# A change to a kernel

A Trainium2 kernel in raw Bass. Each change is traced through the code before it is run; then its result is given, and at the end why.

## The inputs

From the reference program:

~~~python
kernel_name = 'mk_prb_d1_jaxref_r8_79e585'
~~~

The reference program's inputs, by name, type and shape:

~~~text
L0_attn_X: float32 [2, 1024, 128]
L0_attn_Wq: float32 [16, 128, 128]
L0_attn_bq: float32 [16, 128]
L0_attn_Wk: float32 [16, 128, 128]
L0_attn_bk: float32 [16, 128]
L0_attn_Wv: float32 [16, 128, 64]
L0_attn_bv: float32 [16, 64]
L0_attn_Wo: float32 [1024, 128]
L0_attn_bo: float32 [128]
L0_attn_gamma: float32 [128]
L0_attn_beta: float32 [128]
L0_attn_lam: float32 []
L0_ffn_alpha: float32 []
L0_ffn_w_gate: float32 [128, 8]
L0_ffn_b_gate: float32 [8]
L0_ffn_W1m: float32 [128, 512]
L0_ffn_b1m: float32 [512]
L0_ffn_W2m: float32 [512, 128]
L0_ffn_b2m: float32 [128]
L0_ffn_W1e: float32 [8, 128, 512]
L0_ffn_b1e: float32 [8, 512]
L0_ffn_W2e: float32 [8, 512, 128]
L0_ffn_b2e: float32 [8, 128]
~~~

## The kernel

This version passes the check below. Parts that the changes do not touch are left out, as marked.

~~~python
from contextlib import ExitStack
import concourse.bass as bass
from concourse import mybir
F32 = mybir.dt.float32
F32R = mybir.dt.float32r
U32 = mybir.dt.uint32
ALU = mybir.AluOpType
ACT = mybir.ActivationFunctionType
AX = mybir.AxisListType
P = 128
B, S, E = 2, 1024, 128
H, D = 16, 64
TOK = B * S
NT = TOK // P
TB = S // P
IT = B * H
STEPS = IT * TB
QB = 4
KC = S // P
HID, NEXP, TOPK = 512, 8, 2
HC = HID // P
SETS = 1 + B * TOPK
LAG = 3
BANK = 512
UNITS = B * (1 + TOPK) * HC
SET_MAIN = 5 + B
SET_STEPS = SET_MAIN + 1 + 2 * (SETS - 1) + B + 2 * B + (SETS - 1)
COEF_AT, BIAS_AT, SUM_AT, ADD_AT = 148, (149, 150, 153, 154), (156, 157), (161, 164, 169, 172)
W2_AT = (177, 178, 180, 181, 185, 186, 188, 189)
OUT_LAG = 4
SQRT_AT = 5
BODY = 2 * TB
PROJ_AT = (2, 6)
SPLIT_W_AT = 7
W_COLS = 5 * D
NW = 2
LN_EPS = 1e-5
OUT_SCALE = 0.2
QK_SCALE = 0.125
def build(nc, X, Wq, bq, Wk, bk, Wv, bv, Wo, bo, gamma, beta, lam,
          alpha, w_gate, b_gate, W1m, b1m, W2m, b2m, W1e, b1e, W2e, b2e, out):
    v_scratch = nc.dram_tensor("v_scratch", (NT, P, H * D), F32, kind="Internal").ap()
    w_scratch = nc.dram_tensor("w_scratch", (2 * H, P, W_COLS), F32, kind="Internal").ap()
    gate_scratch = nc.dram_tensor("gate_scratch", (1, B * TOPK), F32, kind="Internal").ap()
    with ExitStack() as ctx:
        def sb(name, cols, dt=F32):
            return ctx.enter_context(nc.sbuf_tensor(name, [P, cols], dt))
        def sem(name):
            return ctx.enter_context(nc.semaphore(name))
        x_all = sb("x_all", NT * E)
        x3 = x_all[:, :].rearrange("p (t e) -> p t e", e=E)
        xT_hi = sb("xT_hi", TOK, F32R)
        xT_lo = sb("xT_lo", TOK, F32R)
# ... lines 54 to 82 left out
        mean_tok = small[:, 100:102]
# ... lines 84 to 96 left out
        l_inv = small[:, 176:176 + 32]
        wg = small[:, 208:216]
        lam_in = small[:, 216:217]
        al_in = small[:, 217:218]
# ... lines 101 to 104 left out
        vh4 = v_h[:, :].rearrange("p (n c d) -> p n c d", n=2, c=KC)
        bv_bc = o_t[:, :]
        wv_raw = w1_raw[:, 0:H * D]
        wv_hi, wv_lo = k_hi[:, S:S + H * D], k_lo[:, S:S + H * D]
        v_st = pt[:, :].rearrange("p (t n) -> p t n", t=TB)
        w1_hi, w1_lo = ([t[i // 2][:, i % 2 * HID:(i % 2 + 1) * HID] for i in range(SETS)]
                        for t in ((q_hi, qx_hi, k_hi), (q_lo, qx_lo, k_lo)))
        hidden = [pt[:, i * S:(i + 1) * S] for i in range(4)]
        y_sq = pt[:, 4 * S:6 * S].rearrange("p (t e) -> p t e", e=E)
        w1r3 = w1_raw[:, :].rearrange("p (s n) -> p s n", s=SETS)
        w24 = w2[:, :].rearrange("p (s c e) -> p s c e", s=SETS, c=HC)
        ps = ctx.enter_context(nc.psum_tensor("ps", [P, 8 * BANK], F32))
        slot = [ps[:, i * S:(i + 1) * S] for i in range(3)]
        pt_ps = ps[:, 6 * BANK:7 * BANK]
        o_ps = ps[:, 7 * BANK:8 * BANK]
        x_loaded = [sem(f"x_loaded{i}") for i in range(3)]
        small_loaded, bias_loaded, rows_loaded = sem("small_loaded"), sem("bias_loaded"), sem("rows_loaded")
        wv_loaded, wo_loaded, experts_loaded = sem("wv_loaded"), sem("wo_loaded"), sem("experts_loaded")
        main_loaded = sem("main_loaded")
        id_ready, ln_step, sqrt_done = sem("id_ready"), sem("ln_step"), sem("sqrt_done")
        xn_ready, xt_ps, xt_hi, xt_lo = sem("xn_ready"), sem("xt_ps"), sem("xt_hi"), sem("xt_lo")
        wv_split, v_mm, v_evac = sem("wv_split"), sem("v_mm"), sem("v_evac")
        v_stored = [sem(f"v_stored{i}") for i in range(TB)]
        route, route_mm, route_act = sem("route"), sem("route_mm"), sem("route_act")
        gates_out, gates_in, set_step = sem("gates_out"), sem("gates_in"), sem("set_step")
        bias_table, bias_ready = sem("bias_table"), sem("bias_ready")
        w_loaded, w_ready = [[sem(f"{what}{i}") for i in range(NW)] for what in ("w_loaded", "w_ready")]
        w_split, w_stored, proj_mm = sem("w_split"), sem("w_stored"), sem("proj_mm")
        hi_done, lo_done, q_crossed = sem("hi_done"), sem("lo_done"), sem("q_crossed")
        v_loaded = [sem(f"v_loaded{i}") for i in range(2)]
        s_ready, max_done, exp_done = sem("s_ready"), sem("max_done"), sem("exp_done")
        recip_done = sem("recip_done")
        scaled, mix_done = sem("scaled"), sem("mix_done")
        pt_ready, pt_evac = sem("pt_ready"), sem("pt_evac")
        pv_done, o_evac, y_mm, y_evac = sem("pv_done"), sem("o_evac"), sem("y_mm"), sem("y_evac")
        w1_split, h_mm = sem("w1_split"), sem("h_mm")
        h_done, out_mm, f_out = sem("h_done"), sem("out_mm"), sem("f_out")
        y_started, lny, lny_sqrt = sem("y_started"), sem("lny"), sem("lny_sqrt")
        stored = sem("stored")
        def after(eng, s, count):
            if not isinstance(count, int) or count > 0:
                eng.wait_ge(s, count)
        def now(g, k, lag=0):
            return not isinstance(g, int) or 0 <= g * BODY + k - lag < STEPS
        def attention(eng, step, lag, beside=None):
            for k in range(BODY):
                step(0, k)
            with eng.Fori(1, STEPS // BODY - 1) as g:
                for k in range(BODY):
                    step(g, k)
            for k in range(BODY):
                step(STEPS // BODY - 1, k)
            for k in range(lag):
                step(STEPS // BODY, k)
                if beside:
                    beside(k)
        TILES = []
        for k in range(BODY):
            TILES += [(k, 0), (k, 1)] + [(k, "proj")] * (k % TB in PROJ_AT)
        SLOT = {tile: n % 3 for n, tile in enumerate(TILES)}
        assert len(TILES) % 3 == 0
        def slot_free(g, tile):
            n = TILES.index(tile) - 3
            g, (k, what) = (g, TILES[n]) if n >= 0 else (g - 1, TILES[n])
            if isinstance(g, int) and (g < 0 or (what == "proj" and not now(g, k, -TB))):
                return None
            if what == "proj":
                return lo_done, 2 * (2 * g + k // TB) + 3 + PROJ_AT.index(k % TB)
            return exp_done, 2 * (g * BODY + k) + what + 1
        def xt_bank(i):
            bank = (6, 7, 2, 3)[i]
            return ps[:, bank * BANK:(bank + 1) * BANK]
        def raw_w(n, c0, c1):
            return wqk_raw[:, n % 2 * W_COLS + c0:n % 2 * W_COLS + c1]
        def w_of(part, n):
            return part[:, n % NW * W_COLS:(n % NW + 1) * W_COLS]
        block = ctx.enter_context(nc.Block())
        @block.sync
        def _(sp):
            xv = X.rearrange("b (t p) e -> p (b t) e", p=P)
            half_b = TB // 2
            for part in range(2):
                t = slice(part * half_b, (part + 1) * half_b)
                sp.dma_start(x3[:, t, :], xv[:, t, :]).then_inc(x_loaded[part], 16)
            sp.dma_start(x3[:, TB:NT, :], xv[:, TB:NT, :]).then_inc(x_loaded[2], 16)
            sp.dma_start(wv_raw.rearrange("p (h d) -> p h d", h=H), Wv.rearrange("h e d -> e h d"))\
                .then_inc(wv_loaded, 16)
            sp.dma_start(bv_bc, bv.rearrange("h d -> (h d)").partition_broadcast(P)).then_inc(rows_loaded, 16)
            for i, v in enumerate((gamma, beta, bo)):
                sp.dma_start(gb_bc[:, i * E:(i + 1) * E], v.partition_broadcast(P)).then_inc(rows_loaded, 16)
            for half in range(2):
                sp.dma_start(wo3[half * D:(half + 1) * D, :, :], Wo.rearrange("(h d) e -> d h e", d=D))\
                    .then_inc(wo_loaded, 16)
            def load_set(s_, w1, b1, w2_, b2, loaded):
                sp.dma_start(w1r3[:, s_, :], w1).then_inc(loaded, 16)
                sp.dma_start(w24[:, s_, :, :], w2_.rearrange("(c p) e -> p c e", p=P)).then_inc(loaded, 16)
                sp.dma_start(b1_col[:, s_ * HC:(s_ + 1) * HC], b1).then_inc(loaded, 16)
                sp.dma_start(b2_bc[:, s_ * E:(s_ + 1) * E], b2.partition_broadcast(P)).then_inc(loaded, 16)
            sp.wait_ge(wv_split, 2)
            load_set(0, W1m, b1m, W2m, b2m, main_loaded)
            def cross_q(par):
                cols = slice(par * S, (par + 1) * S)
                for part, crossed in ((q_hi, qx_hi), (q_lo, qx_lo)):
                    for half in range(2):
                        sp.dma_start(crossed[half * D:(half + 1) * D, cols].bitcast(F32),
                                     part[(1 - half) * D:(2 - half) * D, cols].bitcast(F32)).then_inc(q_crossed, 16)
            def load_v(b, h, par):
                sp.dma_start(v_h[:, par * KC * D:(par + 1) * KC * D].rearrange("p (c d) -> p c d", d=D),
                             v_scratch.rearrange("(b c) p (h d) -> b h p c d", b=B, d=D)
                             [bass.ds(b, 1), bass.ds(h, 1), :, :, :].rearrange("o u p c d -> (o u p) c d"))\
                    .then_inc(v_loaded[par], 16)
            def load_w(n):
                after(sp, w_ready[n % NW], 32 * (n // NW))
                for col, src, cols in ((0, Wk, P), (P, Wk, D), (P + D, Wq, P)):
                    sp.dma_start(raw_w(n, col, col + cols), src[n, :, 0:cols]).then_inc(w_loaded[n % NW], 16)
            def store_w(n):
                sp.wait_ge(w_ready[n % NW], 32 * (n // NW + 1))
                for i, part in enumerate((wqk_hi, wqk_lo)):
                    sp.dma_start(w_scratch[2 * n + i, :, :], w_of(part, n).bitcast(F32)).then_inc(w_stored, 16)
            def reload_w(n):
                for i, part in enumerate((wqk_hi, wqk_lo)):
                    sp.dma_start(w_of(part, n).bitcast(F32), w_scratch[2 * (n - H) + i, :, :]).then_inc(w_ready[n % NW], 16)
            sp.wait_ge(lo_done, 1)
            cross_q(0)
            load_w(1)
            for i in range(NT):
                sp.wait_ge(v_evac, 2 * i + 2)
                sp.dma_start(v_scratch[i, :, :], v_st[:, i % TB, :]).then_inc(v_stored[i % TB], 16)
                if i % 2 and i // 2 < NW:
                    store_w(i // 2)
                    load_w(i // 2 + 2)
            sp.wait_ge(route, 14)
            sp.dma_start(gate_scratch.rearrange("o (b k) -> (o b) k", b=B), gate_w).then_inc(gates_out, 16)
            for b in range(B):
                for c in range(TOPK):
                    e = sp.value_load(top_idx[b:b + 1, c:c + 1], min_val=0, max_val=NEXP - 1)
                    load_set(1 + TOPK * b + c, W1e[bass.ds(e, 1), :, :].rearrange("o a n -> (o a) n"),
                             b1e[bass.ds(e, 1), :, :].rearrange("o p c -> (o p) c"),
                             W2e[bass.ds(e, 1), :, :].rearrange("o n e -> (o n) e"),
                             b2e[bass.ds(e, 1), :].rearrange("o n -> (o n)"), experts_loaded)
            sp.wait_ge(gates_out, 16)
            sp.dma_start(gates, gate_scratch.rearrange("o n -> (o n)").partition_broadcast(P))\
                .then_inc(gates_in, 16)
            for v in v_stored:
                sp.wait_ge(v, 16 * B)
            load_v(0, 0, 0)
            def prepare(n):
                par = n % 2
                sp.wait_ge(lo_done, 2 * n + 1)
                cross_q(par)
                after(sp, pv_done, 2 * n - 2)
                load_v(n // H, n % H, par)
                if NW <= n + NW - 1 < H:
# ... lines 258 to 266 left out
            ov = out.rearrange("b (t p) e -> p (b t) e", p=P)
            for i in range(NT // 4):
                sp.wait_ge(f_out, i + 1)
                sp.dma_start(ov[:, 4 * i:4 * i + 4, :], y3[:, 4 * i:4 * i + 4, :]).then_inc(stored, 16)
            sp.wait_ge(stored, 16 * NT // 4)
        @block.gpsimd
        def _(pool):
            pool.memset(ident[:, :], 0.0).then_inc(id_ready, 1)
            pool.wait_ge(id_ready, 1)
            pool.affine_select(out=ident[:, :], in_=ident[:, :], compare_op=ALU.not_equal, fill=1.0,
                               base=0, pattern=[[-1, P]], channel_multiplier=1).then_inc(id_ready, 1)
            pool.dma_start(wg, w_gate).then_inc(small_loaded, 16)
            pool.dma_start(bg_bc, b_gate.partition_broadcast(B)).then_inc(small_loaded, 16)
            pool.dma_start(lam_in, lam.partition_broadcast(P)).then_inc(small_loaded, 16)
            pool.dma_start(al_in, alpha.partition_broadcast(P)).then_inc(small_loaded, 16)
            pool.memset(one, 1.0).then_inc(id_ready, 1)
            pool.memset(eighth, QK_SCALE).then_inc(id_ready, 1)
            def split_w(n):
                hi, lo = w_of(wqk_hi, n), w_of(wqk_lo, n)
                pool.wait_ge(w_loaded[n % NW], 48 * (n // NW + 1))
                pool.tensor_scalar(raw_w(n, 3 * D, W_COLS), raw_w(n, 3 * D, W_COLS), eighth, one, ALU.mult, ALU.mult)\
                    .then_inc(w_split, 1)
                after(pool, proj_mm, 2 * (n - NW) + 2)
                pool.wait_ge(w_split, 2 * n + 1)
                pool.tensor_scalar(hi, raw_w(n, 0, W_COLS), one, one, ALU.mult, ALU.mult)\
                    .then_inc(w_split, 1)
                pool.wait_ge(w_split, 2 * n + 2)
                pool.tensor_tensor(lo, raw_w(n, 0, W_COLS), hi.bitcast(F32), ALU.subtract).then_inc(w_ready[n % NW], 32)
            def start_y():
                pool.wait_ge(rows_loaded, 64)
                pool.tensor_copy(y3, gb_bc[:, 2 * E:3 * E].unsqueeze(1).to_broadcast([P, NT, E]))\
                    .then_inc(y_started, 1)
            bias = b2_bc[:, :].rearrange("p (s e) -> p s e", s=SETS)
            def set_main():
                pool.wait_ge(route, 14)
                pool.tensor_copy(coef[:, 0:1], a_mix).then_inc(set_step, 1)
                pool.tensor_scalar(gb_bc[:, 0:2 * E], gb_bc[:, 0:2 * E], OUT_SCALE, None, ALU.mult)\
                    .then_inc(set_step, 1)
                pool.wait_ge(main_loaded, 64)
                pool.wait_ge(set_step, 1)
                pool.tensor_scalar(bias[:, 0, :], bias[:, 0, :], coef[:, 0:1], one, ALU.mult, ALU.mult).then_inc(set_step, 1)
                pool.tensor_scalar(w2[:, 0:HC * E], w2[:, 0:HC * E], coef[:, 0:1], one, ALU.mult, ALU.mult)\
                    .then_inc(set_step, 1)
                pool.wait_ge(set_step, 3)
                pool.tensor_tensor(bias[:, 0, :], bias[:, 0, :], gb_bc[:, E:2 * E], ALU.add).then_inc(set_step, 1)
                pool.wait_ge(set_step, 5)
                pool.wait_ge(xn_ready, 2 * B)
                for b in range(B):
                    add_row(bias[:, 0, :], b * TB, (b + 1) * TB)
            def add_row(row, t0, t1):
                xb = x3[:, t0:t1, :]
                pool.tensor_tensor(xb, xb, row.unsqueeze(1).to_broadcast([P, t1 - t0, E]), ALU.add)\
                    .then_inc(set_step, 1)
            def set_expert(n):
                if n == COEF_AT:
                    pool.wait_ge(gates_in, 16)
                    pool.wait_ge(experts_loaded, 64 * (SETS - 1))
                    pool.wait_ge(route, 14)
                    pool.tensor_scalar(coef[:, 1:SETS], gates, a_rest, None, ALU.mult).then_inc(set_step, 1)
                if n in BIAS_AT:
# ... lines 327 to 330 left out
                if n in SUM_AT:
                    first = 1 + TOPK * SUM_AT.index(n)
                    pool.wait_ge(set_step, SET_MAIN + SETS)
                    pool.tensor_tensor(bias[:, first, :], bias[:, first, :], bias[:, first + 1, :], ALU.add)\
                        .then_inc(set_step, 1)
                if n in ADD_AT:
# ... lines 337 to 339 left out
                if n in W2_AT:
                    part = W2_AT.index(n)
                    cols = slice((2 + part) * HC * E // 2, (3 + part) * HC * E // 2)
                    s_ = 1 + part // 2
                    pool.tensor_scalar(w2[:, cols], w2[:, cols], coef[:, s_:s_ + 1], one, ALU.mult, ALU.mult)\
                        .then_inc(set_step, 1)
            pool.wait_ge(id_ready, 4)
            pool.wait_ge(w_loaded[0], 48)
            pool.tensor_scalar(raw_w(0, 3 * D, W_COLS), raw_w(0, 3 * D, W_COLS), eighth, one, ALU.mult, ALU.mult)\
                .then_inc(w_split, 1)
            pool.wait_ge(w_split, 2)
            pool.tensor_tensor(w_of(wqk_lo, 0), raw_w(0, 0, W_COLS), w_of(wqk_hi, 0).bitcast(F32), ALU.subtract)\
                .then_inc(w_ready[0], 32)
            pool.wait_ge(wv_split, 1)
            pool.tensor_tensor(wv_lo, wv_raw, wv_hi.bitcast(F32), ALU.subtract).then_inc(wv_split, 1)
            start_y()
            for n in range(1, NW):
                split_w(n)
            set_main()
            def step(g, k):
                n, km = g * BODY + k, (k - 1) % BODY
                if now(g, k, 1):
                    e1 = p_mix[:, km % 4 * S:(km % 4 + 1) * S]
                    e2 = e2_buf[:, km % 4 * S:(km % 4 + 1) * S]
                    pool.wait_ge(recip_done, 2 * n)
                    pool.tensor_scalar(e2, e2, l_inv[:, 2 * km + 1:2 * km + 2], l1_neg[:, km % 4:km % 4 + 1],
                                       ALU.mult, ALU.mult).then_inc(scaled, 1)
                    pool.wait_ge(scaled, n)
                    pool.tensor_tensor(e1, e1, e2, ALU.add).then_inc(mix_done, 1)
                if k % TB == SPLIT_W_AT and g * 2 + k // TB + NW < H:
                    split_w(g * 2 + k // TB + NW)
                set_expert(n)
                s_ = k - TB - 1
                if isinstance(g, int) and g == STEPS // BODY - 1 and 0 <= s_ < SETS:
                    pool.wait_ge(s_ready, 2 * TB * (IT - 1))
                    pool.tensor_scalar(w1_hi[s_], w1r3[:, s_, :], one, one, ALU.mult, ALU.mult)\
                        .then_inc(w1_split, 1)
                    pool.wait_ge(w1_split, 2 * s_ + 1)
                    pool.tensor_tensor(w1_lo[s_], w1r3[:, s_, :], w1_hi[s_].bitcast(F32), ALU.subtract)\
                        .then_inc(w1_split, 1)
# ... lines 380 to 382 left out
        def _(pe):
            pe.wait_ge(id_ready, 2)
            def turn_x(b):
                for i in range(b * TB, (b + 1) * TB):
                    if i % 4 == 0:
                        pe.wait_ge(xn_ready, i // 4 + 1)
                    mm = pe.transpose(xt_bank(i // 4)[:, i % 4 * P:(i % 4 + 1) * P], p_mix[:, i * E:(i + 1) * E],
                                      ident[:, :])
                    if i % 4 == 3:
                        mm.then_inc(xt_ps, 1)
            def proj(n, par, w_count, w, into):
                t0 = n // H * S
                pe.wait_ge(w_ready[par], w_count)
                for j, (wt, a) in enumerate(((wqk_hi, xT_hi), (wqk_lo, xT_hi), (wqk_hi, xT_lo))):
                    for half in range(2):
                        if isinstance(n, int) and n == 0 and j != 1:
                            pe.wait_ge((xt_hi, xt_hi, xt_lo)[j], half + 1)
                        col = par * W_COLS + (half * D if w else 3 * D)
                        mm = pe.matmul(into[:, half * BANK:(half + 1) * BANK], wt[:, col:col + P],
                                       a[:, bass.ds(t0 + half * BANK, BANK)], start=j == 0, stop=j == 2)
                mm.then_inc(proj_mm, 1)
            turn_x(0)
            proj(0, 0, 32, 0, slot[0])
            proj(0, 0, 32, 1, slot[2])
            turn_x(1)
            pe.wait_ge(wv_split, 2)
            for i in range(NT):
                for hv in range(2):
                    u = 2 * i + hv
                    bank = 4 + (u + 2) % 4
                    if u == 2:
                        pe.wait_ge(lo_done, 2)
                    if u % 8 == 0:
                        pe.wait_ge(xt_lo, i // 4 + 1)
                    if u == 14:
                        pe.wait_ge(route, 2)
                        pe.wait_ge(small_loaded, 64)
                        pe.matmul(ps[0:B, 2 * BANK:2 * BANK + NEXP], mean_tok, wg, start=True, stop=True)\
                            .then_inc(route_mm, 1)
                    after(pe, v_evac, u - 3)
                    for j, (a, w) in enumerate(((xT_hi, wv_hi), (xT_lo, wv_hi), (xT_hi, wv_lo))):
                        mm = pe.matmul(ps[:, bank * BANK:(bank + 1) * BANK], a[:, i * P:(i + 1) * P],
                                       w[:, hv * BANK:(hv + 1) * BANK], start=j == 0, stop=j == 2)
                    mm.then_inc(v_mm, 1)
            pe.wait_ge(v_evac, 2 * NT)
            def open_scores(g, k, s):
                free = slot_free(g, (k, s))
                if free:
                    pe.wait_ge(*free)
            def product(g, k, s, t, half):
                a, ax, b = ((q_hi, qx_hi, k_hi), (q_lo, qx_lo, k_hi), (q_hi, qx_hi, k_lo))[t]
                q0, k0 = k // TB * S + (k % TB) * P, k // TB * S
                r = (s + half) % 2
                rows = slice(r * D, (r + 1) * D)
                return pe.matmul(slot[SLOT[k, s]][:, half * BANK:(half + 1) * BANK],
                                 (ax if half else a)[rows, q0:q0 + P],
                                 b[rows, k0 + half * BANK:k0 + (half + 1) * BANK], start=t == 0, stop=t == 2)
            def open_turn(g, k, half):
                n = g * BODY + k - LAG
                if half == 0:
                    pe.wait_ge(mix_done, n + 1)
                after(pe, pt_evac, 2 * n + half)
                pe.nop(nofuse=True)
            def turn(k, half, c0):
                rows = slice(half * D, (half + 1) * D)
                for c in range(c0, c0 + KC // 2):
                    col = (k - LAG) % 4 * S + c * P
                    mm = pe.transpose(pt_ps[:, c * D:(c + 1) * D], p_mix[rows, col:col + P], ident[rows, rows])
                return mm
            def pv(g, kb, c0):
                blk = g * (BODY // QB) + kb
                if c0 == 0:
                    pe.wait_ge(pt_evac, 2 * QB * (blk + 1))
                    after(pe, y_evac, blk)
                    if kb % 2 == 0:
                        pe.wait_ge(v_loaded[kb // 2], 16 * (g + 1))
                for c in (c0, c0 + 1):
                    half = c % 2
                    mm = pe.matmul(o_ps[half * D:(half + 1) * D, :], vh4[:, (kb // 2) % 2, c, :],
                                   pt4[:, kb % 2, c, :], start=c < 2, stop=c >= KC - 2,
                                   skip_group_check=True)
                if c0 == KC - 2:
                    mm.then_inc(pv_done, 1)
            def out_proj(g, kb):
                head = (g * 2 + kb // 2 - 1) % H
                pe.wait_ge(o_evac, g * (BODY // QB) + kb - 1)
                for t in range(QB):
                    col = (kb % 2) * BANK + t * P
                    mm = pe.matmul(o_ps[:, t * E:(t + 1) * E], o_t[:, col:col + P],
                                   wo_dup[:, bass.ds(head * E, E)], start=True, stop=True, skip_group_check=True)
                mm.then_inc(y_mm, 1)
            def step(g, k):
                kb, j = divmod(k, QB)
                if now(g, k):
                    if k % TB == 0:
                        pe.wait_ge(lo_done, 2 * (g * 2 + k // TB) + 2)
                        pe.wait_ge(q_crossed, 64 * (g * 2 + k // TB + 1))
                    open_scores(g, k, 0)
                    product(g, k, 0, 0, 0)
                if now(g, k, LAG + 1):
                    open_turn(g, k - 1, 1)
                    turn(k - 1, 1, 0)
                if now(g, k):
                    product(g, k, 0, 1, 0)
                if now(g, k, LAG + 1):
                    turn(k - 1, 1, KC // 2).then_inc(pt_ready, 1)
                if now(g, k):
                    product(g, k, 0, 2, 0)
                    product(g, k, 0, 0, 1)
                    open_scores(g, k, 1)
                    product(g, k, 1, 0, 1)
                    product(g, k, 0, 1, 1)
                    product(g, k, 1, 1, 1)
                    product(g, k, 0, 2, 1).then_inc(s_ready, 1)
                    product(g, k, 1, 2, 1)
                    product(g, k, 1, 0, 0)
                if now(g, k, LAG):
                    open_turn(g, k, 0)
                    turn(k, 0, 0)
                if now(g, k):
                    product(g, k, 1, 1, 0)
                if now(g, k, LAG):
                    turn(k, 0, KC // 2).then_inc(pt_ready, 1)
                if now(g, k):
                    product(g, k, 1, 2, 0).then_inc(s_ready, 1)
                back = 1 if j == 3 else 2
                if j in (3, 0) and now(g, k - j, back * QB):
                    pv(g, kb - back, 0 if j == 3 else 4)
                    pv(g, kb - back, 2 if j == 3 else 6)
                if j == 1 and now(g, k - j, 2 * QB):
                    out_proj(g, kb)
                if k % TB in PROJ_AT and now(g, k, -TB):
                    free = slot_free(g, (k, "proj"))
                    if free:
                        pe.wait_ge(*free)
                    proj(g * 2 + k // TB + 1, (k // TB + 1) % 2, 32 * (g + k // TB + 1), PROJ_AT.index(k % TB), slot[SLOT[k, "proj"]])
            def hidden_mm(u):
                b, i = divmod(u, (1 + TOPK) * HC)
                f, c = divmod(i, HC)
                set_ = 0 if f == 0 else TOPK * b + f
                after(pe, h_done, u - 2)
                for j, (w, a) in enumerate(((w1_hi, xT_hi), (w1_lo, xT_hi), (w1_hi, xT_lo))):
                    for half in range(2):
                        t0 = b * S + half * BANK
                        mm = pe.matmul(slot[u % 3][:, half * BANK:(half + 1) * BANK],
                                       w[set_][:, c * P:(c + 1) * P],
                                       a[:, t0:t0 + BANK], start=j == 0, stop=j == 2)
                mm.then_inc(h_mm, 1)
            def output_mm(u):
                b, i = divmod(u, (1 + TOPK) * HC)
                f, c = divmod(i, HC)
                pe.wait_ge(h_done, u + 1)
                if i == 0:
                    after(pe, f_out, 2 * b)
                for t in range(TB):
                    out_ps = ps[:, 6 * BANK + t * E:6 * BANK + (t + 1) * E]
                    mm = pe.matmul(out_ps, hidden[u % 4][:, t * P:(t + 1) * P],
                                   w24[:, 0 if f == 0 else TOPK * b + f, c, :],
                                   start=i == 0 and t % 4 == 0, stop=i == (1 + TOPK) * HC - 1,
                                   skip_group_check=True)
                mm.then_inc(out_mm, 1)
            def start_hidden(k):
                if k == 1:
                    pe.wait_ge(exp_done, 2 * STEPS)
                    pe.wait_ge(w1_split, 2 * SETS)
                if 1 <= k <= OUT_LAG:
                    hidden_mm(k - 1)
# ... lines 550 to 563 left out
        def _(act):
# ... lines 565 to 571 left out
            def high_x(i):
                act.wait_ge(xt_ps, i + 1)
                act.activation(xT_hi[:, i * BANK:(i + 1) * BANK], xt_bank(i), ACT.Copy,
                               accum_out=rowsum[:, i:i + 1]).then_inc(xt_hi, 1)
            def sqrt_var(b):
                act.wait_ge(ln_step, 7 * b + 3)
                act.activation(std_x[:, b * TB:(b + 1) * TB], var_x[:, b * TB:(b + 1) * TB], ACT.Sqrt)\
                    .then_inc(sqrt_done, 1)
            sqrt_var(0)
            act.wait_ge(w_split, 1)
            act.activation(w_of(wqk_hi, 0), raw_w(0, 0, W_COLS), ACT.Copy).then_inc(w_split, 1)
            high_x(0)
            high_x(1)
            act.wait_ge(wv_loaded, 16)
            act.activation(wv_hi, wv_raw, ACT.Copy).then_inc(wv_split, 1)
            sqrt_var(1)
            act.wait_ge(bias_loaded, 64)
            bias3 = bias_of.rearrange("p (h w) -> p h w", w=3)
            act.mul(bias3[:, :, 0], bq_in, QK_SCALE).then_inc(bias_table, 1)
            act.activation(bias3[:, :, 1], bk_in, ACT.Copy).then_inc(bias_table, 1)
            act.activation(bias3[:, :, 2], bkx_in, ACT.Copy).then_inc(bias_table, 1)
            act.wait_ge(bias_table, 3)
            def next_bias(n, par):
                act.activation(bias_now[par], bias_of[:, bass.ds(n % H * 3, 3)], ACT.Copy).then_inc(bias_ready, 1)
            def high_part(n, par, w, tile):
                act.wait_ge(bias_ready, n + 1)
                act.wait_ge(proj_mm, 2 * n + 1 + w)
                if w == 0:
                    act.activation(q_hi[:, par * S:(par + 1) * S], tile, ACT.Identity, bias=bias_now[par][:, 0:1],
                                   scale=1.0).then_inc(hi_done, 1)
                else:
                    for half in range(2):
                        hi = act.activation(k_hi[:, par * S + half * BANK:par * S + (half + 1) * BANK],
                                            tile[:, half * BANK:(half + 1) * BANK], ACT.Identity,
                                            bias=bias_now[par][:, 1 + half:2 + half], scale=1.0)
                    hi.then_inc(hi_done, 1)
            next_bias(0, 0)
            high_part(0, 0, 0, slot[0])
            high_part(0, 0, 1, slot[2])
            high_x(2)
            high_x(3)
            act.wait_ge(route, 5)
            act.activation(prob, logit, ACT.Exp, bias=lg_max, scale=1.0, accum_out=lg_sum).then_inc(route_act, 1)
            def exps(g, k, s):
                n = g * BODY + k
                act.wait_ge(max_done, 2 * n + s + 1)
                if s == 0:
                    after(act, pt_ready, 2 * (n - 3))
                else:
                    after(act, mix_done, n - 3)
                m, l = (k % 2) * 2 + s, (k % 4) * 2 + s
                act.activation((p_mix, e2_buf)[s][:, k % 4 * S:(k % 4 + 1) * S], slot[SLOT[k, s]], ACT.Exp,
                               bias=neg_max[:, m:m + 1], scale=1.0, accum_out=l_sum[:, l:l + 1])\
                    .then_inc(exp_done, 1)
            def evac_pt(g, k, half):
                kb, j = divmod(k - LAG, QB)
                if half == 0 and isinstance(g, int) and g * BODY + k == LAG:
                    for v in v_stored:
                        act.wait_ge(v, 16 * B)
                if half == 0 and j == 0:
                    after(act, pv_done, g * (BODY // QB) + kb - 1)
                act.wait_ge(pt_ready, 2 * (g * BODY + k - LAG) + half + 1)
                act.activation(pt4[:, kb % 2, :, j * P + half * D:j * P + (half + 1) * D],
                               pt_ps.rearrange("p (c q) -> p c q", c=KC), ACT.Copy).then_inc(pt_evac, 1)
            def step(g, k):
                p = k - 1
                if p % TB in PROJ_AT and now(g, p, -TB):
                    high_part(g * 2 + p // TB + 1, (p // TB + 1) % 2, PROJ_AT.index(p % TB),
                              slot[SLOT[p, "proj"]])
                if now(g, k, LAG):
                    evac_pt(g, k, 0)
                if now(g, k):
                    exps(g, k, 0)
                if k % TB in PROJ_AT and now(g, k):
                    exps(g, k, 1)
                if now(g, k, LAG):
                    evac_pt(g, k, 1)
                if k % TB not in PROJ_AT and now(g, k):
                    exps(g, k, 1)
                n, par = g * 2 + k // TB + 1, (k // TB + 1) % 2
                if k % TB == 0 and now(g, k, -TB):
                    next_bias(n, par)
            def gelu(u):
                if u == SQRT_AT:
                    act.wait_ge(lny, 10)
                    act.activation(std_x, var_x, ACT.Sqrt).then_inc(lny_sqrt, 1)
                b, i = divmod(u, (1 + TOPK) * HC)
                f, c = divmod(i, HC)
                col = (0 if f == 0 else TOPK * b + f) * HC + c
                act.wait_ge(h_mm, u + 1)
                after(act, out_mm, u - 3)
                act.activation(hidden[u % 4], slot[u % 3], ACT.Gelu_apprx_tanh, bias=b1_col[:, col:col + 1],
                               scale=1.0).then_inc(h_done, 1)
            def start_gelu(k):
                if k == 2:
                    act.wait_ge(set_step, SET_STEPS)
                if 2 <= k <= 4:
                    gelu(k - 2)
# ... lines 670 to 673 left out
        def _(dve):
# ... lines 675 to 677 left out
            def inv_std(t, s, base):
                dve.reciprocal(rstd_x[:, t], std_x[:, t]).then_inc(s, 1)
                dve.wait_ge(s, base + 1)
                dve.tensor_tensor(tmp_x[:, t], rstd_x[:, t], rstd_x[:, t], ALU.mult).then_inc(s, 1)
                dve.wait_ge(s, base + 2)
                dve.scalar_tensor_tensor(out=tmp_x[:, t], in0=tmp_x[:, t], scalar=-0.5, in1=var_x[:, t],
                                         op0=ALU.mult, op1=ALU.mult).then_inc(s, 1)
                dve.wait_ge(s, base + 3)
                dve.scalar_tensor_tensor(out=rstd_x[:, t], in0=tmp_x[:, t], scalar=1.5, in1=rstd_x[:, t],
                                         op0=ALU.add, op1=ALU.mult).then_inc(s, 1)
            def low_x(i):
                dve.wait_ge(xt_hi, i + 1)
                dve.tensor_tensor(xT_lo[:, i * BANK:(i + 1) * BANK], xt_bank(i),
                                  xT_hi[:, i * BANK:(i + 1) * BANK].bitcast(F32), ALU.subtract).then_inc(xt_lo, 1)
            def stats(t0, t1):
                for t in range(t0, t1):
                    last = dve.bn_stats(parts[:, t, :], x3[:, t, :])
                return last
            def moments_of(b):
                dve.wait_ge(ln_step, 7 * b + 1)
                for t in range(b * TB, (b + 1) * TB):
                    last = dve.bn_aggr(moments[:, t, :], parts[:, t, :])
                last.then_inc(ln_step, 1)
                dve.wait_ge(ln_step, 7 * b + 2)
                dve.tensor_scalar(var_x[:, b * TB:(b + 1) * TB], moments[:, b * TB:(b + 1) * TB, 1],
                                  LN_EPS, None, ALU.add).then_inc(ln_step, 1)
            def normalise(b):
                dve.wait_ge(sqrt_done, b + 1)
                inv_std(slice(b * TB, (b + 1) * TB), ln_step, 7 * b + 3)
                dve.wait_ge(ln_step, 7 * b + 7)
                for t in range(b * TB, (b + 1) * TB):
                    norm = dve.tensor_scalar(xn3[:, t, :], x3[:, t, :], moments[:, t, 0:1], rstd_x[:, t:t + 1],
                                             ALU.subtract, ALU.mult)
                    if t % 4 == 3:
                        norm.then_inc(xn_ready, 1)
            dve.wait_ge(x_loaded[0], 16)
            stats(0, TB // 2)
# ... lines 715 to 721 left out
            low_x(1)
            stats(TB + TB // 2, NT).then_inc(ln_step, 1)
            moments_of(1)
            normalise(1)
            def low_part(n, par, w, tile):
                dve.wait_ge(hi_done, 2 * n + 1 + w)
                if w == 0:
                    cols = slice(par * S, (par + 1) * S)
                    dve.scalar_tensor_tensor(out=q_lo[:, cols], in0=tile, scalar=bias_now[par][:, 0:1],
                                             in1=q_hi[:, cols].bitcast(F32), op0=ALU.add, op1=ALU.subtract)\
                        .then_inc(lo_done, 1)
                else:
                    for half in range(2):
                        cols = slice(par * S + half * BANK, par * S + (half + 1) * BANK)
                        lo = dve.scalar_tensor_tensor(out=k_lo[:, cols], in0=tile[:, half * BANK:(half + 1) * BANK],
                                                      scalar=bias_now[par][:, 1 + half:2 + half],
                                                      in1=k_hi[:, cols].bitcast(F32), op0=ALU.add, op1=ALU.subtract)
                    lo.then_inc(lo_done, 1)
            def evac_v(first, end):
                for u in range(first, end):
                    i, hv = divmod(u, 2)
                    bank = 4 + (u + 2) % 4
                    dve.wait_ge(v_mm, u + 1)
                    if hv == 0:
                        after(dve, v_stored[i % TB], 16 * (i // TB))
                    dve.tensor_tensor(v_st[:, i % TB, hv * BANK:(hv + 1) * BANK],
                                      ps[:, bank * BANK:(bank + 1) * BANK],
                                      bv_bc[:, hv * BANK:(hv + 1) * BANK], ALU.add).then_inc(v_evac, 1)
            low_part(0, 0, 0, slot[0])
            low_part(0, 0, 1, slot[2])
            low_x(2)
            low_x(3)
            dve.tensor_tensor(mean_tok, rowsum[:, 0:4:2], rowsum[:, 1:4:2], ALU.add).then_inc(route, 1)
            dve.wait_ge(route, 1)
            dve.tensor_scalar(mean_tok, mean_tok, 1.0 / S, None, ALU.mult).then_inc(route, 1)
            dve.wait_ge(rows_loaded, 64)
            evac_v(0, 12)
            dve.wait_ge(route_mm, 1)
            dve.tensor_tensor(logit, ps[0:B, 2 * BANK:2 * BANK + NEXP], bg_bc, ALU.add).then_inc(route, 1)
            dve.wait_ge(route, 3)
            dve.tensor_reduce(lg_max, logit, AX.X, ALU.max, negate=True).then_inc(route, 1)
            dve.tensor_scalar(a_mix, al_in, 0.1, 1.0, ALU.max, ALU.min).then_inc(route, 1)
            evac_v(12, 20)
            dve.wait_ge(route_act, 1)
            dve.reciprocal(lg_sum, lg_sum).then_inc(route, 1)
            dve.wait_ge(route, 6)
            dve.tensor_scalar(prob, prob, lg_sum, None, ALU.mult).then_inc(route, 1)
            dve.wait_ge(route, 7)
            dve.max(top8, prob).then_inc(route, 1)
            dve.wait_ge(route, 8)
            dve.max_index(top_idx[0:B, :], top8, prob).then_inc(route, 1)
            dve.tensor_tensor(lg_sum, top8[:, 0:1], top8[:, 1:2], ALU.add).then_inc(route, 1)
            dve.wait_ge(route, 10)
            dve.reciprocal(lg_sum, lg_sum).then_inc(route, 1)
            dve.wait_ge(route, 11)
            dve.tensor_scalar(gate_w, top8[:, 0:TOPK], lg_sum, None, ALU.mult).then_inc(route, 1)
            dve.tensor_scalar(lam_neg, lam_in, -1.0, None, ALU.mult).then_inc(route, 1)
            dve.tensor_scalar(a_rest, a_mix, -1.0, 1.0, ALU.mult, ALU.add).then_inc(route, 1)
            evac_v(20, 2 * NT)
            def row_max(g, k, s):
                m = (k % 2) * 2 + s
                dve.wait_ge(s_ready, 2 * (g * BODY + k) + s + 1)
                dve.tensor_reduce(neg_max[:, m:m + 1], slot[SLOT[k, s]], AX.X, ALU.max, negate=True)\
                    .then_inc(max_done, 1)
            def add_y(g, kb):
                if isinstance(g, int) and g == 0 and kb == 2:
                    dve.wait_ge(y_started, 1)
                dve.wait_ge(y_mm, g * (BODY // QB) + kb - 1)
                tile0 = (g * 2 + kb // 2 - 1) // H * TB + (kb % 2) * QB
                for t in range(QB):
                    tile = y_acc[:, bass.ds((tile0 + t) * E, E)]
                    r1 = (((kb - 2) * QB + t) % BODY) * 2
                    add = dve.scalar_tensor_tensor(out=tile, in0=o_ps[:, t * E:(t + 1) * E],
                                                   scalar=l_inv[:, r1:r1 + 1], in1=tile,
                                                   op0=ALU.mult, op1=ALU.add)
                add.then_inc(y_evac, 1)
            def step(g, k):
                kb, j = divmod(k, QB)
                m, km = g * BODY + k - 1, (k - 1) % BODY
                l, r, e = (km % 4) * 2, km * 2, km % 4
                def inv_sums():
                    dve.wait_ge(exp_done, 2 * m + 2)
                    after(dve, scaled, m - 3)
                    dve.reciprocal(l_inv[:, r:r + 2], l_sum[:, l:l + 2]).then_inc(recip_done, 1)
                    dve.tensor_scalar(l1_neg[:, e:e + 1], l_sum[:, l:l + 1], lam_neg, None, ALU.mult)\
                        .then_inc(recip_done, 1)
                if j == 3 and now(g, k - j, 2 * QB):
                    add_y(g, kb)
                if j == 3 and now(g, k, 1):
                    inv_sums()
                if now(g, k):
                    row_max(g, k, 0)
                if j == 1 and now(g, k, 1):
                    inv_sums()
                p = k - 1
                if p % TB in PROJ_AT and now(g, p, -TB):
                    low_part(g * 2 + p // TB + 1, (p // TB + 1) % 2, PROJ_AT.index(p % TB),
                             slot[SLOT[p, "proj"]])
                if now(g, k):
                    row_max(g, k, 1)
                if j in (0, 2) and now(g, k, 1):
                    inv_sums()
                if j == 0 and now(g, k - j, 2 * QB):
                    dve.wait_ge(pv_done, g * (BODY // QB) + kb - 1)
                    dve.tensor_copy(o_t[:, (kb % 2) * BANK:(kb % 2 + 1) * BANK], o_ps).then_inc(o_evac, 1)
            def norm_y(part):
# ... lines 828 to 830 left out
                def over_tokens(v):
                    return v[:, tiles].unsqueeze(2).to_broadcast([P, TB, E])
                if part in (0, 1):
                    dve.wait_ge(y_evac, STEPS // QB)
                    dve.tensor_reduce(sum_x[:, tiles], yb, AX.X, ALU.add).then_inc(lny, 1)
                    if half:
                        dve.wait_ge(lny, 2)
# ... lines 838 to 844 left out
                elif part in (6, 7):
                    dve.wait_ge(lny, 6 + half)
                    dve.tensor_reduce(sum_x[:, tiles], y_sq[:, tiles, :], AX.X, ALU.add).then_inc(lny, 1)
                    if half:
                        dve.wait_ge(lny, 9)
                        dve.tensor_scalar(var_x, sum_x, 1.0 / E, LN_EPS, ALU.mult, ALU.add).then_inc(lny, 1)
            def finish_y(part):
                if part == 0:
                    dve.wait_ge(lny_sqrt, 1)
                    inv_std(slice(0, NT), lny, 10)
                elif part <= 3 * B:
                    b, what = divmod(part - 1, 3)
                    tiles = slice(b * TB, (b + 1) * TB)
                    yb = y3[:, tiles, :]
                    other = (rstd_x[:, tiles].unsqueeze(2).to_broadcast([P, TB, E]),
                             gb_bc[:, 0:E].unsqueeze(1).to_broadcast([P, TB, E]), x3[:, tiles, :])[what]
                    dve.wait_ge(lny, 13 + part)
                    dve.tensor_tensor(yb, yb, other, (ALU.mult, ALU.mult, ALU.add)[what]).then_inc(lny, 1)
            def sum_up(b):
                dve.wait_ge(lny, 17 + 3 * b)
                dve.wait_ge(out_mm, (b + 1) * UNITS // B)
                for quad in range(2):
                    bank = ps[:, (6 + quad) * BANK:(7 + quad) * BANK]
                    part = y_acc[:, (2 * b + quad) * BANK:(2 * b + quad + 1) * BANK]
                    dve.tensor_tensor(part, part, bank, ALU.add).then_inc(f_out, 1)
            attention(dve, step, 2 * QB)
            for part in range(9):
# ... lines 872 to 876 left out
_INS = ["L0_attn_X", "L0_attn_Wq", "L0_attn_bq", "L0_attn_Wk", "L0_attn_bk", "L0_attn_Wv", "L0_attn_bv",
# ... lines 878 to 880 left out
def kernel(**inputs):
# ... lines 882 to 886 left out
    for name in _INS:
# ... lines 888 to 894 left out
        args.append(nc.dram_tensor(f"in_{name}", a.shape, mybir.dt.from_np(a.dtype), kind="ExternalInput").ap())
    args.append(nc.dram_tensor("out", (B, S, E), F32, kind="ExternalOutput").ap())
# ... lines 897 to 900 left out
~~~

## The check

Each version is built for the chip and then run in the instruction-level simulator with its race detector on. The run must end, and the outputs must be finite and agree with the reference within bounds. A version can fail by a data race, a semaphore race, a deadlock, NaN or inf, wrong values, a read of memory that it has not written, or a refusal by the build. The simulator fills memory that was never written with NaN and refuses most reads of bytes that still belong to an earlier tile.

## Change 1, to the kernel above

~~~diff
--- before.py
+++ after.py
@@ -124,6 +124,7 @@
         id_ready, ln_step, sqrt_done = sem("id_ready"), sem("ln_step"), sem("sqrt_done")
         xn_ready, xt_ps, xt_hi, xt_lo = sem("xn_ready"), sem("xt_ps"), sem("xt_hi"), sem("xt_lo")
         wv_split, v_mm, v_evac = sem("wv_split"), sem("v_mm"), sem("v_evac")
+        v_copied, v_added = sem("v_copied"), sem("v_added")
         v_stored = [sem(f"v_stored{i}") for i in range(TB)]
         route, route_mm, route_act = sem("route"), sem("route_mm"), sem("route_act")
         gates_out, gates_in, set_step = sem("gates_out"), sem("gates_in"), sem("set_step")
@@ -171,6 +172,14 @@
             if what == "proj":
                 return lo_done, 2 * (2 * g + k // TB) + 3 + PROJ_AT.index(k % TB)
             return exp_done, 2 * (g * BODY + k) + what + 1
+        def by_act(u):
+            return u % 4 == 3
+        def v_part(u):
+            i, hv = divmod(u, 2)
+            return v_st[:, i % TB, hv * BANK:(hv + 1) * BANK]
+        def v_bank(u):
+            bank = 4 + (u + 2) % 4
+            return ps[:, bank * BANK:(bank + 1) * BANK]
         def xt_bank(i):
             bank = (6, 7, 2, 3)[i]
             return ps[:, bank * BANK:(bank + 1) * BANK]
@@ -228,7 +237,8 @@
             cross_q(0)
             load_w(1)
             for i in range(NT):
-                sp.wait_ge(v_evac, 2 * i + 2)
+                sp.wait_ge(v_evac, 2 * i + 2 - (i + 1) // 2)
+                after(sp, v_added, (i + 1) // 2)
                 sp.dma_start(v_scratch[i, :, :], v_st[:, i % TB, :]).then_inc(v_stored[i % TB], 16)
                 if i % 2 and i // 2 < NW:
                     store_w(i // 2)
@@ -352,10 +362,19 @@
                 .then_inc(w_ready[0], 32)
             pool.wait_ge(wv_split, 1)
             pool.tensor_tensor(wv_lo, wv_raw, wv_hi.bitcast(F32), ALU.subtract).then_inc(wv_split, 1)
-            start_y()
             for n in range(1, NW):
                 split_w(n)
+            pool.wait_ge(xn_ready, 2 * B)
+            start_y()
+            def bias_v(first, end):
+                for u in range(first, end, 4):
+                    pool.wait_ge(v_copied, u // 4 + 1)
+                    hv = u % 2
+                    pool.tensor_tensor(v_part(u), v_part(u), bv_bc[:, hv * BANK:(hv + 1) * BANK], ALU.add)\
+                        .then_inc(v_added, 1)
+            bias_v(3, 24)
             set_main()
+            bias_v(27, 2 * NT)
             def step(g, k):
                 n, km = g * BODY + k, (k - 1) % BODY
                 if now(g, k, 1):
@@ -404,27 +423,33 @@
             turn_x(0)
             proj(0, 0, 32, 0, slot[0])
             proj(0, 0, 32, 1, slot[2])
+            def values(u):
+                i, hv = divmod(u, 2)
+                if u == 2:
+                    pe.wait_ge(lo_done, 2)
+                if u % 8 == 0:
+                    pe.wait_ge(xt_lo, i // 4 + 1)
+                if by_act(u):
+                    after(pe, v_copied, u // 4)
+                else:
+                    after(pe, v_evac, u - 3 - u // 4)
+                for j, (a, w) in enumerate(((xT_hi, wv_hi), (xT_lo, wv_hi), (xT_hi, wv_lo))):
+                    mm = pe.matmul(v_bank(u), a[:, i * P:(i + 1) * P],
+                                   w[:, hv * BANK:(hv + 1) * BANK], start=j == 0, stop=j == 2)
+                mm.then_inc(v_mm, 1)
+            pe.wait_ge(wv_split, 2)
+            values(0)
+            values(1)
             turn_x(1)
-            pe.wait_ge(wv_split, 2)
-            for i in range(NT):
-                for hv in range(2):
-                    u = 2 * i + hv
-                    bank = 4 + (u + 2) % 4
-                    if u == 2:
-                        pe.wait_ge(lo_done, 2)
-                    if u % 8 == 0:
-                        pe.wait_ge(xt_lo, i // 4 + 1)
-                    if u == 14:
-                        pe.wait_ge(route, 2)
-                        pe.wait_ge(small_loaded, 64)
-                        pe.matmul(ps[0:B, 2 * BANK:2 * BANK + NEXP], mean_tok, wg, start=True, stop=True)\
-                            .then_inc(route_mm, 1)
-                    after(pe, v_evac, u - 3)
-                    for j, (a, w) in enumerate(((xT_hi, wv_hi), (xT_lo, wv_hi), (xT_hi, wv_lo))):
-                        mm = pe.matmul(ps[:, bank * BANK:(bank + 1) * BANK], a[:, i * P:(i + 1) * P],
-                                       w[:, hv * BANK:(hv + 1) * BANK], start=j == 0, stop=j == 2)
-                    mm.then_inc(v_mm, 1)
-            pe.wait_ge(v_evac, 2 * NT)
+            for u in range(2, 2 * NT):
+                if u == 14:
+                    pe.wait_ge(route, 2)
+                    pe.wait_ge(small_loaded, 64)
+                    pe.matmul(ps[0:B, 2 * BANK:2 * BANK + NEXP], mean_tok, wg, start=True, stop=True)\
+                        .then_inc(route_mm, 1)
+                values(u)
+            pe.wait_ge(v_copied, 2 * NT // 4)
+            pe.wait_ge(v_evac, 2 * NT - 2 * NT // 4)
             def open_scores(g, k, s):
                 free = slot_free(g, (k, s))
                 if free:
@@ -489,13 +514,13 @@
                 if now(g, k):
                     product(g, k, 0, 2, 0)
                     product(g, k, 0, 0, 1)
+                    product(g, k, 0, 1, 1)
                     open_scores(g, k, 1)
                     product(g, k, 1, 0, 1)
-                    product(g, k, 0, 1, 1)
+                    product(g, k, 0, 2, 1).then_inc(s_ready, 1)
                     product(g, k, 1, 1, 1)
-                    product(g, k, 0, 2, 1).then_inc(s_ready, 1)
+                    product(g, k, 1, 0, 0)
                     product(g, k, 1, 2, 1)
-                    product(g, k, 1, 0, 0)
                 if now(g, k, LAG):
                     open_turn(g, k, 0)
                     turn(k, 0, 0)
@@ -610,8 +635,16 @@
             high_part(0, 0, 1, slot[2])
             high_x(2)
             high_x(3)
+            def copy_v(u):
+                act.wait_ge(v_mm, u + 1)
+                after(act, v_stored[u // 2 % TB], 16 * (u // 2 // TB))
+                act.activation(v_part(u), v_bank(u), ACT.Copy).then_inc(v_copied, 1)
+            for u in range(3, 16, 4):
+                copy_v(u)
             act.wait_ge(route, 5)
             act.activation(prob, logit, ACT.Exp, bias=lg_max, scale=1.0, accum_out=lg_sum).then_inc(route_act, 1)
+            for u in range(19, 2 * NT, 4):
+                copy_v(u)
             def exps(g, k, s):
                 n = g * BODY + k
                 act.wait_ge(max_done, 2 * n + s + 1)
@@ -740,13 +773,13 @@
             def evac_v(first, end):
                 for u in range(first, end):
                     i, hv = divmod(u, 2)
-                    bank = 4 + (u + 2) % 4
+                    if by_act(u):
+                        continue
                     dve.wait_ge(v_mm, u + 1)
                     if hv == 0:
                         after(dve, v_stored[i % TB], 16 * (i // TB))
-                    dve.tensor_tensor(v_st[:, i % TB, hv * BANK:(hv + 1) * BANK],
-                                      ps[:, bank * BANK:(bank + 1) * BANK],
-                                      bv_bc[:, hv * BANK:(hv + 1) * BANK], ALU.add).then_inc(v_evac, 1)
+                    dve.tensor_tensor(v_part(u), v_bank(u), bv_bc[:, hv * BANK:(hv + 1) * BANK], ALU.add)\
+                        .then_inc(v_evac, 1)
             low_part(0, 0, 0, slot[0])
             low_part(0, 0, 1, slot[2])
             low_x(2)
~~~

### Trace

1. The hunks in order.
 - Semaphores: `v_copied` and `v_added` are new.
 - Helpers: `by_act(u)` (true for `u % 4 == 3`), `v_part(u)` (a slice of `v_st`), `v_bank(u)` (PSUM bank `4 + (u + 2) % 4`).
 - SP: the store of tile i waits on `v_evac` with a new count and on `v_added`.
 - Pool: `start_y` moves behind `split_w` and a wait on `xn_ready`; `bias_v` adds `bv_bc` into `v_st` in place, around `set_main`.
 - PE: value matmuls become `values(u)`, with 0 and 1 ahead of `turn_x(1)`; waits are split between `v_copied` and `v_evac`; the closing wait is split too.
 - PE attention: the score products are reordered within a step.
 - ACT: `copy_v` for u = 3, 7, ..., 31, on either side of the routing Exp.
 - DVE: `evac_v` skips u with `by_act(u)`.

2. Banks. Units 0, 1, 2, 3 go to banks 6, 7, 4, 5, and unit 4 returns to 6. So unit u overwrites what unit u-4 left. u and u-4 share their residue mod 4, hence their evacuating engine.

3. SP counts. DVE evacuations: u=0→1, 1→2, 2→3, 4→4, 5→5, 6→6, 8→7. Tile i=0 needs 2 and `2 * i + 2 - (i + 1) // 2` gives 2. Tile 1 (units 2, 3) needs 3 and gets 4-1=3, with `v_added` at 1. Tile 2 needs 5 and gets 6-1=5. Tile 15 needs 24 and gets 32-8=24, with `v_added` 8. Do those counts admit an early store? They agree with the needed counts at each of these trips.

4. Is `values(1)` safe on bank 7, which is `xt_bank(1)`? `values` waits only `xt_lo` 1 at u=0. The earlier `proj(0, ...)` waits `(xt_hi, xt_hi, xt_lo)[j], half + 1`, so at j=2, half=1 it needs `xt_lo` 2, meaning `low_x(1)` has finished reading bank 7; that in turn followed `xt_hi` 2. The early matmuls are ordered behind both readers. The wait on `wv_split` 2 now precedes `turn_x(1)`: its two increments come from ACT after `high_x(1)` and Pool after `wv_split` 1, neither of which needs `turn_x(1)`. No cycle arises there. `turn_x(1)` writes banks 2 and 3, apart from banks 6 and 7.

5. The ACT-side reuse of bank 5: `after(pe, v_copied, u // 4)`. u=3 has no wait on `v_copied`, and bank 5 was half of `slot[2]`, whose last reader is covered by `lo_done` 2, waited for at u=2. u=7 waits 1, the copy of unit 3; u=31 waits 7, the copy of unit 27. These counts are exact.

6. The DVE-side reuse: `after(pe, v_evac, u - 3 - u // 4)`. Unit 4 overwrites bank 6, read by the evacuation of unit 0, which raises `v_evac` to 1. The formula gives 4-3-1 = 0, and `after` emits no wait for an integer count of 0. Unit 5 overwrites bank 7 of unit 1 and needs 2; it gets 5-3-1 = 1. Unit 6 needs 3 and gets 2. Unit 8 overwrites unit 4, whose evacuation is number 4; it gets 8-3-2 = 3. Unit 16 overwrites unit 12 (number 10) and gets 16-3-4 = 9. The last DVE unit, 30, overwrites unit 26 (number 21) and gets 30-3-7 = 20. The reason: u-3 counts units 0 to u-4, of which only u//4 - 1 have residue 3, since unit u-1, u-2 or u-3 of that residue lies outside the range. Each count is one short.

7. Does another wait supply the missing order for unit 4? PE between `values(0)` and `values(4)`: `turn_x(1)` waits `xn_ready` 3 and 4, raised by `normalise(1)`; u=2 waits `lo_done` 2, raised by `low_part(0, 0, 1, slot[2])`; u=3 has no `v_copied` wait. On DVE the printed order is `normalise(1)`, the two `low_part` calls, `low_x(2)`, `low_x(3)`, the two mean instructions, `dve.wait_ge(rows_loaded, 64)`, then `evac_v(0, 12)`. Everything PE has waited for lies before the evacuation of unit 0. `dve.wait_ge(v_mm, u + 1)` orders unit 0's matmul before its read, but nothing orders that read before unit 4's matmuls. In time the gap is not close either: after `lo_done` 2 PE has only units 2 and 3 ahead of unit 4, while DVE still has two 512-column `low_x` operations and the mean. Writing and reading one bank from PE and DVE at once is what the Trainium skill's PSUM page calls a collision: the hardware does not arbitrate, and colliding reads mostly return wrong data. Under the former `u - 3` over all units, unit 4 waited for 1, so the removed block carried the wait that is now missing.

8. Remaining places: Pool's `bias_v`. Its `v_copied` wait covers ACT's write of the same `v_part(u)`; `bv_bc` is covered by `rows_loaded` 64 in `start_y`, and `v_st` and `bv_bc` are SBUF, so Pool may touch both. Reuse of a `v_st` slot in `copy_v` waits `v_stored`: u=19 is tile 9, `v_stored[1]` at 16, and the store of tile 1 had waited for `v_added` 1. DVE's unit 18 of that tile takes the same wait.

9. Can the engines block? `bias_v(3, 24)` needs copies 5 and 6, which ACT issues after `route` 5. DVE reaches 5 after `evac_v(0, 12)` and `route_mm`, which PE raises before unit 14; none of these needs `set_main`. `set_main` needs `route` 14, after DVE `evac_v(12, 20)`; unit 16 needs `v_stored[0]`, and unit 18 `v_stored[1]`, whose store needs `v_added` 1, ahead of `set_main` on Pool. `main_loaded` is issued by SP before its store loop. PE's closing counts are 8 and 24, both reached. No cycle in the printed lines.

10. Score products: in each step each half still runs t=0, 1, 2 with `start` on t=0, and every half lies in its own bank. `s_ready` for s=0 sits on `product(g, k, 0, 2, 1)`, after `product(g, k, 0, 2, 0)`; for s=1 on the final `product(g, k, 1, 2, 0)`. `open_scores(g, k, 1)` still precedes the first write of its slot. The order of finishing matmuls in program order is stated for TensorE by the skill's PSUM page, so one increment covers the earlier halves.

11. Weighing: unit 4 on PE overwrites bank 6 with no order against DVE's evacuation of unit 0, on every schedule, and the same shortfall recurs up to unit 30. Wrong values of V would follow, but the race detector should meet the unordered PSUM accesses first. The partly left-out functions do not touch these waits. The forecast is a data race.

Verdict before the run: it fails with a data race (chance of passing: 3 in 100).

### Result

The version failed with a data race.

~~~text
PsumBankConflict: PSUM bank conflict (core 0): DVE READ(ps) and the earlier PE WRITE(ps) both use PSUM bank 6, partitions 0-31, and nothing orders them: the earlier instruction is PE instruction #43 and engine DVE is only synchronized with PE instructions through #34.
Prior Instruction I-1922 :  PE Matmult out=[dt.float32@ps_set+3072:[[4096, 128], [1, 512]]] in=[dt.float32r@k_lo_set+1024:[[2048, 128], [1, 512]], dt.float32r@xT_hi_set+256:[[2048, 128], [1, 128]]] start_tensor_calc=False stop_tensor_calc=True tile_size=(128, 128) tile_position=(0, 0)  update:S[v_mm]++1
Current Instruction I-5618 : DVE TensorTensor wait:S[v_mm]>=1 out=[dt.float32@pt_set:[[8192, 128], [1, 512]]] in=[dt.float32@ps_set+3072:[[4096, 128], [1, 512]], dt.float32@o_t_set:[[1024, 128], [1, 512]]] op=AluOpType.add  update:S[v_evac]++1
~~~

## Trying a fix

Step 6 found this. PE instruction #43 reads `xT_hi` at 256, so it is unit 4's last matmul into bank 6; the DVE read with `S[v_mm]>=1` is unit 0's evacuation. The computed wait is 0, but must be 1; generally `u - 2 - u // 4`.

~~~diff
--- before.py
+++ after.py
@@ -433,5 +433,5 @@
                     after(pe, v_copied, u // 4)
                 else:
-                    after(pe, v_evac, u - 3 - u // 4)
+                    after(pe, v_evac, u - 2 - u // 4)
                 for j, (a, w) in enumerate(((xT_hi, wv_hi), (xT_lo, wv_hi), (xT_hi, wv_lo))):
                     mm = pe.matmul(v_bank(u), a[:, i * P:(i + 1) * P],
~~~

The new counts are 1, 2, 3 for units 4 to 6, 4 for unit 8, 10 for unit 16 and 21 for unit 30: each exactly the evacuation of unit u-4. Units 0 to 2 still get no wait. Each awaited evacuation needs only matmuls already issued, so no cycle should arise. A second fault, in the moved `start_y`, the in-place bias or the reordered products, could have been hidden; the printed waits cover these, which leaves a small risk from left-out lines. Chance of passing: 93 in 100.

The patched version passed the check.

The run confirms that the race on bank 6 is gone and that no second fault showed in the simulator; the patched version was not run on a chip. The patch cures the fault with exact counts and gives up no part of the change. The forecast's "needs only matmuls already issued" is false: the evacuation of unit 18, awaited by unit 22, also needs `v_stored[1]` at 16, and that store needs `v_added` 1.

## Why change 1 failed

Unit u may overwrite its bank only after unit u-4 is evacuated, so its wait may leave out only the ACT units up to u-4. Before the change DVE evacuated every unit, and `u - 3` was exact.

A chip would be harmed (not run): an early overwrite loses unit 0's values, and by the Trainium skill's PSUM page the hardware does not arbitrate an overlap, whose reads mostly return wrong data.

The trace in hindsight. The forecast was right. Step 6 decided it, and step 7 showed that no other wait fills the gap; both hold and rest on printed lines alone.

The recount agrees with the message: 8 transposes, 12 projection matmuls, 6 for units 0 and 1 and 8 more transposes make 34; units 2, 3 and 4 add 9, giving #43. DVE's link to #34 runs through `xt_ps`, `xt_hi` and `low_x(3)`.

The patched version's pass fits the closures in steps 3 to 5 and 8 to 10 under the simulator.

To carry over. When evacuations of a rotating set of PSUM banks are split between two engines with a semaphore each, recount every reuse wait, beginning with the first reuse: subtract only the other engine's units up to the one being overwritten, not up to the current one.
